# A change to a kernel

A Trainium2 kernel in raw Bass. Each change is traced through the code before it is run; then its result is given, and at the end why.

## The inputs

From the reference program:

~~~python
kernel_name = 'mk_macaron_d1_jaxref_r8_591c04'
~~~

The reference program's inputs, by name, type and shape:

~~~text
L0_attn_x: float32 [4, 512, 128]
L0_attn_Wa: float32 [128, 16]
L0_attn_ba: float32 [16]
L0_attn_We: float32 [128, 16]
L0_attn_be: float32 [16]
L0_attn_Wi: float32 [128, 128]
L0_attn_Wo: float32 [128, 128]
L0_attn_Wv: float32 [128, 128]
L0_attn_Wout: float32 [128, 128]
L0_attn_chi: float32 [16]
L0_attn_beta_p: float32 [16]
L0_attn_iv_p: float32 [16]
L0_attn_ov_p: float32 [16]
L0_ffn_gate_w: float32 [128, 8]
L0_ffn_Wg: float32 [8, 128, 256]
L0_ffn_Wu: float32 [8, 128, 256]
L0_ffn_Wd: float32 [8, 256, 128]
~~~

## The kernel

This version passes the check below. Parts that the changes do not touch are left out, as marked.

~~~python
import math
from contextlib import ExitStack
import concourse.bass as bass
from concourse import mybir
P = 128
F32 = mybir.dt.float32
F32R = mybir.dt.float32r
F16 = mybir.dt.float16
BF16 = mybir.dt.bfloat16
U32 = mybir.dt.uint32
I32 = mybir.dt.int32
ALU = mybir.AluOpType
ACT = mybir.ActivationFunctionType
AX = mybir.AxisListType
LOWEST = -3.0e38
LN_EPS = 1e-5
SUM_EPS = 1e-8
class Steps:
    def __init__(self, eng, sem, turn=0, per=0):
        self.eng, self.sem, self.before, self.n, self.per = eng, sem, turn * per, 0, per
    def did(self, ins):
        self.n += 1
        ins.then_inc(self.sem, 1)
    def settle(self):
        self.eng.wait_ge(self.sem, self.before + self.n)
    def end_turn(self):
        assert self.n == self.per, (self.n, self.per)
def macaron_block(nc, x_in, Wa, ba, We, be, Wi, Wo, Wv, Wout, chi, beta_p, iv_p, ov_p, gate_w, Wg, Wu, Wd, out):
    B, S, D = x_in.shape
    H = Wa.shape[1]
    DH = D // H
    E, _, I = Wg.shape
    K = max(1, int(S / E * 2))
    C = S // P
    CL = C // 2
    T = B * C
    BE = B * E
    MI = I // P
    G = 4
    HG = H // G
    PAIRS = HG // 2
    VW = 32
    SCORE_SCALE = 1.0 / math.sqrt(DH)
    assert D == P and K == P and S == 512 and DH == 8 and H == 16 and MI == 2 and E == 8 and BE == 32
    with ExitStack() as ctx:
        def sb(name, shape, dt=F32):
            return ctx.enter_context(nc.sbuf_tensor(name, shape, dt))
        def sem(name):
            return ctx.enter_context(nc.semaphore(name))
# ... lines 50 to 70 left out
        xnT = sb("xnT", [P, B, S])
# ... lines 72 to 91 left out
        slot = sb("slot", [P, C, BE], F16)
# ... lines 93 to 108 left out
        q_stack = sb("q_stack", [P, G, PAIRS, S], F32R)
        k_stack = sb("k_stack", [P, G, HG, S], F32R)
        v_ext = sb("v_ext", [P, G, C, HG, VW])
        neg_max = sb("neg_max", [P, G, C, HG])
        max_rows = sb("max_rows", [HG, 2, S], F32R)
# ... lines 114 to 125 left out
        wy_lo = part_hi[:].rearrange("p u q (b d) -> p u (q b) d", d=D)[:, :, B:2 * B]
        place = q_stack[:].rearrange("p (u b) q s -> p u (b q) s", u=2)
        moeT = combined[:].rearrange("p (b c) d -> p b (c d)", b=B)
        w_rot = sb("w_rot", [P, D])
        hp = sb("hp", [P, 16])
        row_i = sb("row_i", [P, 2], I32)
        parts_dram = nc.dram_tensor("parts_dram", [2, B, H, DH, 4, S], F32, kind="Internal").ap()
        zero_rows_dram = nc.dram_tensor("zero_rows_dram", [PAIRS, S], F32, kind="Internal").ap()
        ps = ctx.enter_context(nc.psum_tensor("ps", [P, 8, 512], F32))
# ... lines 135 to 143 left out
        def by(n, name):
            return [sem(f"{name}{i}") for i in range(n)]
        dve_norm, var_ready, std_ready = by(3, "dve_norm"), by(3, "var_ready"), by(3, "std_ready")
        xn_ready, xn_turned, xnT_ready = by(3, "xn_ready"), by(3, "xn_turned"), by(3, "xnT_ready")
        pool_halves, halves_ready = by(2, "pool_halves"), by(2, "halves_ready")
        logits_ready, dve_route, shifted_ready = by(2, "logits_ready"), by(2, "dve_route"), by(2, "shifted_ready")
# ... lines 150 to 167 left out
        qk_projected, qk_hi_ready, qk_lo_ready = sem("qk_projected"), sem("qk_hi_ready"), sem("qk_lo_ready")
        hi_stored, lo_stored = ([by(2, f"{name}_stored{u}_") for u in range(2)] for name in ("hi", "lo"))
        vae_projected, vae_ready = sem("vae_projected"), sem("vae_ready")
        gate_exp_ready, gate_one_ready, gates_ready = sem("gate_exp_ready"), sem("gate_one_ready"), sem("gates_ready")
        swap_ready, wout_swapped, dve_rot, act_rot, rot_ready = (
            sem("swap_ready"), sem("wout_swapped"), sem("dve_rot"), sem("act_rot"), sem("rot_ready"))
        stacks_loaded, max_rows_loaded = by(G, "stacks_loaded"), by(G, "max_rows_loaded")
        max_scores_ready = sem("max_scores_ready")
        max_taken = sem("max_taken")
        max_turned, max_rows_ready = sem("max_turned"), sem("max_rows_ready")
        scores_ready = sem("scores_ready")
        probs_ready = sem("probs_ready")
        probs_used = sem("probs_used")
        values_ready = sem("values_ready")
        heads_copied = sem("heads_copied")
        heads_turned = sem("heads_turned")
        dve_heads = sem("dve_heads")
        heads_normed = sem("heads_normed")
        combined_turned, combinedT_ready = sem("combined_turned"), sem("combinedT_ready")
        attention_out, x_attended = sem("attention_out"), sem("x_attended")
        head_starts = [(hidden_ready[l], MI) for l in range(2)] + [(weighted_ready[l], 1) for l in range(2)] + [
            (scatter_done[l], 2) for l in range(2)] + [
            (max_taken, 2), (scores_ready, 1), (probs_ready, 2), (probs_used, 2), (heads_copied, 1),
            (heads_turned, 2), (heads_normed, 1)]
        MAX_UNITS = HG * C
        EXP_UNITS = HG * 2
        TURN_BANK, OUT_BANK = (0, 0, 0, 4), (1, 1, 1, 5)
        NORM_AT = 13
        def after(i, o, per, more=0):
            return i * (2 * per) + (per * o + more)
        block = ctx.enter_context(nc.Block())
        @block.sync
        def _(sp):
            for b in range(B):
                sp.dma_start(x[:, b * C:(b + 1) * C, :], x_in[b].rearrange("(c p) d -> p c d", p=P)).then_inc(x_loaded[b], 16)
            sp.dma_start(gate_sb[:], gate_w).then_inc(gate_loaded, 16)
            def load_expert(l, e, u):
                sp.dma_start(wg_sb[:, u:u + 1, :], Wg.rearrange("e d i -> d e i")[:, bass.ds(e, 1), :]).then_inc(expert_loaded[l][u], 16)
                sp.dma_start(wu_sb[:, u:u + 1, :], Wu.rearrange("e d i -> d e i")[:, bass.ds(e, 1), :]).then_inc(expert_loaded[l][u], 16)
                sp.dma_start(wd_sb[:, u:u + 1], Wd.rearrange("e (m p) d -> p e m d", p=P)[:, bass.ds(e, 1)]).then_inc(expert_loaded[l][u], 16)
            load_expert(0, 0, 0)
            load_expert(0, 1, 1)
            for dst, src in ((wi_sb[:], Wi), (wo_sb[:], Wo), (wvae_sb[:, 0:D], Wv), (wvae_sb[:, D:D + H], Wa),
                             (wvae_sb[:, D + H:], We), (wout_sb[:], Wout),
                             (bias_row[:, D:D + H], ba.rearrange("(a h) -> a h", a=1).broadcast_to([P, H])),
# ... lines 213 to 217 left out
            def load_experts(l):
                with sp.Fori(1, E // 2) as i:
                    for u in range(2):
                        sp.wait_ge(down_done[l], 2 * i + (u - 1))
                        load_expert(l, 2 * i + u, u)
            load_experts(0)
            sp.wait_ge(consts_made, 7)
            sp.dma_start(zero_rows_dram, zeros[0:PAIRS].bitcast(F32).rearrange("p (a t) -> p a t", a=1).broadcast_to([PAIRS, 2, S // 2])).then_inc(zero_rows_stored, 16)
            def store_parts(b):
                for qk in range(2):
                    blocks = parts_dram[qk, b].rearrange("h d (m n) t -> m n (h d) t", m=2)
                    for half, (parts, ready, stored) in enumerate(((part_hi, qk_hi_ready, hi_stored), (part_lo, qk_lo_ready, lo_stored))):
                        sp.wait_ge(ready, 2 * b + qk + 1)
                        twice = blocks[half] if qk == 0 else blocks[:, half]
                        sp.dma_start(twice.rearrange("n r t -> r n t"),
                                     parts[:, b % 2, qk, :].bitcast(F32).unsqueeze(1).broadcast_to([P, 2, S])).then_inc(stored[b % 2][qk], 16)
            def load_stacks(b, g):
                for qk in range(2):
                    rows = parts_dram[qk].rearrange("b (g pp jj) d a t -> g jj b (d a) pp t", g=G, pp=PAIRS)
                    for jj in range(2):
                        at = slice(64 * jj, 64 * jj + 4 * DH)
                        stack = q_stack[at, g] if qk == 0 else k_stack[at, g].rearrange("r (pp jj) t -> r jj pp t", jj=2)[:, jj]
                        sp.dma_start(stack.bitcast(F32), rows[g, jj, bass.ds(b, 1)].squeeze(0)).then_inc(stacks_loaded[g], 16)
            def clear_max_rows(g):
                for jj in range(2):
                    sp.dma_start(q_stack[64 * jj + 4 * DH:64 * jj + 4 * DH + 1, g].bitcast(F32), zero_rows_dram).then_inc(stacks_loaded[g], 16)
            def load_max_rows(n, g):
                sp.wait_ge(max_rows_ready, n + 1)
                for jj in range(2):
                    sp.dma_start(q_stack[64 * jj + 32:64 * jj + 33, g].bitcast(F32),
                                 max_rows[2 * jj:2 * jj + 2, g % 2, :].bitcast(F32)).then_inc(max_rows_loaded[g], 16)
            sp.wait_ge(scattered[0], B)
            sp.wait_ge(zero_rows_stored, 16)
            sp.wait_ge(attention_consts, 3)
            for g in range(G):
                clear_max_rows(g)
            store_parts(0)
            store_parts(1)
            for g in range(G):
                for qk in range(2):
                    sp.wait_ge(hi_stored[0][qk], 16)
                    sp.wait_ge(lo_stored[0][qk], 16)
                load_stacks(0, g)
                if g < 2:
                    store_parts(2 + g)
            load_max_rows(0, 0)
            for u in range(2):
                for qk in range(2):
                    sp.wait_ge(hi_stored[u][qk], 16 * B // 2)
                    sp.wait_ge(lo_stored[u][qk], 16 * B // 2)
            load_max_rows(1, 1)
            with sp.Fori(0, B - 1) as b:
                for step in range(1, G + 1):
                    n = b * G + step
                    sp.wait_ge(scores_ready, n * EXP_UNITS + 1)
                    clear_max_rows((step + 3) % G)
                    load_stacks(b + 1, (step + 3) % G)
                    load_max_rows(n + 1, (step + 1) % G)
            for step in range(1, G - 1):
                load_max_rows((B - 1) * G + step + 1, step + 1)
            sp.wait_ge(down_done[0], E)
            load_expert(1, 0, 0)
            load_expert(1, 1, 1)
            load_experts(1)
            for b in range(B):
                sp.wait_ge(x_added[1], b + 1)
                sp.dma_start(out[b].rearrange("(c p) d -> p c d", p=P), x[:, b * C:(b + 1) * C, :]).then_inc(out_stored, 16)
            sp.wait_ge(out_stored, 16 * B)
        @block.gpsimd
        def _(pool):
# ... lines 288 to 307 left out
            def attention_constants():
                nc.gpsimd.memset(bias_row[:, 0:D], 0.0).then_inc(pool_consts, 1)
                nc.gpsimd.memset(v_ext[:], 0.0).then_inc(pool_consts, 1)
                nc.gpsimd.memset(k_stack[:].bitcast(F32), 0.0).then_inc(pool_consts, 1)
                pool.wait_ge(pool_consts, 5)
                nc.gpsimd.memset(v_ext[:, :, :, :, DH + 1:DH + 2], 1.0).then_inc(attention_consts, 1)
                for jj in range(2):
                    pool.wait_ge(attention_consts, 1 + jj)
                    ones_rows = k_stack[64 * jj + 4 * DH:64 * jj + 4 * DH + 1].rearrange("r g (pp jj) t -> r g jj pp t", jj=2)[:, :, jj]
                    nc.gpsimd.memset(ones_rows.bitcast(F32), 1.0).then_inc(attention_consts, 1)
            def halves(l):
                for b in range(B):
                    t = slice(b * C, (b + 1) * C)
                    pool.wait_ge(xn_ready[2 * l], C * (b + 1))
                    nc.gpsimd.tensor_copy(xn_hi[:, t], xn[:, t]).then_inc(pool_halves[l], 1)
                    pool.wait_ge(pool_halves[l], b + 1)
                    nc.gpsimd.tensor_tensor(xn_lo[:, t], xn[:, t], xn_hi[:, t], ALU.subtract).then_inc(halves_ready[l], 1)
# ... lines 325 to 347 left out
            def extend_values(b):
                for g in range(G):
                    if not isinstance(b, int):
                        pool.wait_ge(probs_used, b * (2 * G) + (2 * (g - G) + 4))
                    heads = slice(g * HG, (g + 1) * HG)
                    ex = expression[:, bass.ds(b * C, C), heads].unsqueeze(3)
                    v = vae[:, bass.ds(b * C, C), g * HG * DH:(g + 1) * HG * DH].rearrange("p c (j d) -> p c j d", d=DH)
                    nc.gpsimd.tensor_tensor(v_ext[:, g, :, :, 0:DH], v, ex.broadcast_to([P, C, HG, DH]), ALU.mult).then_inc(values_ready, 1)
                    nc.gpsimd.tensor_copy(v_ext[:, g, :, :, DH:DH + 1], ex).then_inc(values_ready, 1)
            extend_values(0)
# ... lines 358 to 362 left out
        def _(act):
            def root(n, b):
                t = slice(b * C, (b + 1) * C)
                act.wait_ge(var_ready[n], b + 1)
                nc.scalar.activation(std[:, t], mean_var[:, t, 1], ACT.Sqrt).then_inc(std_ready[n], 1)
            def copy_xnT(n, b):
                act.wait_ge(xn_turned[n], b + 1)
                nc.scalar.copy(xnT[:, b, :], ps[:, b, :]).then_inc(xnT_ready[n], 1)
            def rotation():
                act.wait_ge(attn_weights_loaded, 16 * 12)
                nc.scalar.activation(hp[:, 0:3], head_params[:, 0:3], ACT.Exp, scale=-1.0).then_inc(act_rot, 1)
                nc.scalar.activation(hp[:, 3:4], head_params[:, 3:4], ACT.Tanh).then_inc(act_rot, 1)
                act.wait_ge(rot_ready, 1)
                nc.scalar.activation(hp[:, 10:12], hp[:, 8:10], ACT.Sin).then_inc(act_rot, 1)
            def route(l):
                act.wait_ge(shifted_ready[l], 1)
                nc.scalar.activation(expo[:], shifted[:], ACT.Exp).then_inc(exp_ready[l], 1)
                if l == 0:
                    rotation()
                for n in range(2 * B):
                    b, first = n // 2, 4 * (n % 2)
                    act.wait_ge(gathered[l], b + 1)
                    nc.scalar.copy(picked[:, first:first + 4, b, :],
                                   ps[:, 4 + n % 4, :].rearrange("p (e s) -> p e s", e=4)).then_inc(picked_ready[l], 1)
            def experts(l):
                def silus(i, o):
                    for m in range(MI):
                        act.wait_ge(gate_up_done[l], after(i, o, 2 * MI, 2 * m + 1))
                        act.wait_ge(hidden_ready[l], after(i, o, MI, m + 1))
                        nc.scalar.activation(silu[:, m, :], ps[:, 4 + 2 * m, :], ACT.Silu).then_inc(silu_ready[l], 1)
                def copy_down(i, o):
                    act.wait_ge(down_done[l], after(i, o, 1, 1))
                    nc.scalar.copy(down_out[:], ps[:, 6, :]).then_inc(down_copied[l], 1)
                silus(0, 0)
                with act.Fori(0, E // 2 - 1) as i:
                    for o in (1, 2):
                        copy_down(i, o - 1)
                        silus(i, o)
                copy_down(0, E - 2)
                silus(0, E - 1)
                copy_down(0, E - 1)
                for b in range(B):
                    act.wait_ge(scattered[l], b + 1)
                    nc.scalar.mul(moeT[:, b, :], ps[:, b, :], 0.5).then_inc(moeT_ready[l], 1)
            root(0, 0)
            for b in range(B):
                if b < B - 1:
                    root(0, b + 1)
                copy_xnT(0, b)
            route(0)
            experts(0)
            def copy_qk_hi(b):
                for qk in range(2):
                    act.wait_ge(qk_projected, 2 * b + qk + 1)
                    if b >= 2:
                        act.wait_ge(hi_stored[b % 2][qk], 16 * (b // 2))
                    nc.scalar.copy(part_hi[:, b % 2, qk, :], ps[:, 4 + qk, :]).then_inc(qk_hi_ready, 1)
            root(1, 0)
            root(1, 1)
            copy_xnT(1, 0)
            root(1, 2)
            copy_qk_hi(0)
            copy_xnT(1, 1)
            root(1, 3)
            copy_xnT(1, 2)
            copy_qk_hi(1)
            copy_xnT(1, 3)
            copy_qk_hi(2)
            copy_qk_hi(3)
            act.wait_ge(vae_ready, T // 2)
            nc.scalar.activation(gate_exp, vae[:, :, D:], ACT.Exp, scale=-1.0).then_inc(gate_exp_ready, 1)
            def copy_max_rows(n, slot):
                act.wait_ge(max_turned, n + 1)
                nc.scalar.copy(max_rows[:, slot, :], ps[0:HG, 7, :]).then_inc(max_rows_ready, 1)
            copy_max_rows(0, 0)
            def copy_heads(n, slot):
                act.wait_ge(probs_used, n * 2 + 4)
                act.wait_ge(heads_turned, n + 1)
                nc.scalar.copy(heads_out[:, slot, :], ps[:, 6, :]).then_inc(heads_copied, 1)
            def attend(n, g, has_before, has_next):
                for k in range(EXP_UNITS):
                    banks = slice(2 + 2 * (k % 2), 4 + 2 * (k % 2))
                    act.wait_ge(scores_ready, n * EXP_UNITS + (k + 2))
                    act.wait_ge(probs_used, n * 2 + (k // 4 + 1))
                    nc.scalar.activation(probs[:, k].rearrange("p c s -> p (c s)"), ps[:, banks, :].rearrange("p c s -> p (c s)"),
                                         ACT.Exp, scale=SCORE_SCALE).then_inc(probs_ready, 1)
                    if k == 1 and has_next:
                        copy_max_rows(n + 1, (g + 1) % 2)
                    if k == 3 and has_before:
                        copy_heads(n - 1, (g - 1) % 2)
            attend(0, 0, False, True)
            with act.Fori(0, B - 1) as b:
                for step in range(1, G + 1):
                    attend(b * G + step, step % G, True, True)
# ... lines 457 to 469 left out
        def _(dve):
            def norm_stats(n, b, steps):
                tiles = range(b * C, (b + 1) * C)
                for t in tiles:
                    steps.did(nc.vector.bn_stats(out=stats[:, t, :], in_=x[:, t, :]))
                steps.settle()
                for t in tiles:
                    steps.did(nc.vector.bn_aggr(out=mean_var[:, t, :], in_=stats[:, t, :]))
                steps.settle()
                v = mean_var[:, b * C:(b + 1) * C, 1]
                nc.vector.tensor_scalar(v, v, LN_EPS, None, ALU.add).then_inc(var_ready[n], 1)
            def norm_apply(n, b, steps):
                t0 = slice(b * C, (b + 1) * C)
                dve.wait_ge(std_ready[n], b + 1)
                steps.did(nc.vector.reciprocal(rstd[:, t0], std[:, t0]))
                steps.settle()
                for t in range(b * C, (b + 1) * C):
                    nc.vector.tensor_scalar(xn[:, t, :], x[:, t, :], mean_var[:, t, 0:1], rstd[:, t:t + 1],
                                            ALU.subtract, ALU.mult).then_inc(xn_ready[n], 1)
            def rotation_angles(steps):
# ... lines 490 to 493 left out
                for s in range(2):
                    nc.vector.tensor_copy(swapped[:, :, s], straight[:, :, 1 - s]).then_inc(swap_ready, 1)
                steps.did(nc.vector.tensor_scalar(row_i[:, 1:2], row_i[:, 0:1], 4, None, ALU.bitwise_and))
                dve.wait_ge(act_rot, 2)
                steps.did(nc.vector.tensor_scalar(hp[:, 0:3], hp[:, 0:3], 1.0, None, ALU.add))
                steps.settle()
                steps.did(nc.vector.tensor_scalar(hp[:, 15:16], row_i[:, 1:2], -0.5, 1.0, ALU.mult, ALU.add))
# ... lines 501 to 506 left out
                steps.settle()
                nc.vector.tensor_scalar(hp[:, 9:10], hp[:, 7:8], math.pi / 2, None, ALU.add).then_inc(rot_ready, 1)
            def rotation_rows(steps):
                steps.did(nc.vector.tensor_tensor(hp[:, 12:13], hp[:, 5:6], hp[:, 6:7], ALU.mult))
# ... lines 511 to 523 left out
            def route(l):
# ... lines 525 to 577 left out
                steps.settle()
                nc.vector.scalar_tensor_tensor(out=slot[:], in0=slot_before[:], scalar=1.0, in1=taken[:],
                                               op0=ALU.add, op1=ALU.mult).then_inc(slot_ready[l], 1)
                dve.wait_ge(slot_ready[l], 1)
                for b in range(B):
                    for c in range(C):
                        nc.vector.tensor_tensor(pick[:, b, c], slot_row[:].unsqueeze(1).broadcast_to([P, E, K]),
                                                slot[:, c, b * E:(b + 1) * E].unsqueeze(2).broadcast_to([P, E, K]),
                                                ALU.is_equal).then_inc(pick_ready[l], 1)
                dve.wait_ge(facts_gathered[l], 1)
                facts_by_slot = ps[:, 1, 0:5 * BE].rearrange("p (r w) -> p r w", w=5)
                nc.vector.tensor_reduce(indexT[:].rearrange("p b e -> p (b e)"), facts_by_slot[:, :, 0:2], AX.X, ALU.add).then_inc(slot_facts_ready[l], 1)
                nc.vector.tensor_reduce(gateT[:].rearrange("p b e -> p (b e)"), facts_by_slot[:, :, 2:5], AX.X, ALU.add).then_inc(slot_facts_ready[l], 1)
            def experts(l):
                def make_place(i, o):
                    u = o % 2
                    dve.wait_ge(scatter_done[l], after(i, o, 1, 1))
                    for b in range(B):
                        nc.vector.tensor_scalar(place[:, u, b, :], token_row[:], indexT[:, b, bass.ds(2 * i + o, 1)], None,
                                                ALU.is_equal).then_inc(place_ready[l], 1)
                def gate_times_up(i, o):
                    u = o % 2
                    for m in range(MI):
                        dve.wait_ge(silu_ready[l], after(i, o, MI, m + 1))
                        dve.wait_ge(gate_up_done[l], after(i, o, 2 * MI, 2 * m + 2))
                        nc.vector.tensor_tensor(hidden[:, u, m, :], silu[:, m, :], ps[:, 5 - m, :], ALU.mult).then_inc(hidden_ready[l], 1)
                def weigh(i, o, before=True):
                    u = o % 2
                    dve.wait_ge(down_turned[l], after(i, o, 1, 1))
                    if before:
                        dve.wait_ge(scatter_ready[l], after(i, o, 2))
                    nc.vector.tensor_tensor(weighted[:], ps[:, 7, :].rearrange("p (b d) -> p b d", b=B),
                                            gateT[:, :, bass.ds(2 * i + o, 1)].broadcast_to([P, B, D]), ALU.mult).then_inc(weighted_ready[l], 1)
                    dve.wait_ge(weighted_ready[l], after(i, o, 1, 2))
                    dve.wait_ge(scatter_done[l], after(i, o, 1, 1))
                    nc.vector.tensor_copy(wy_hi[:, u], weighted[:]).then_inc(scatter_ready[l], 1)
                    dve.wait_ge(scatter_ready[l], after(i, o, 2, 1))
                    nc.vector.tensor_tensor(wy_lo[:, u], weighted[:], wy_hi[:, u].bitcast(F32), ALU.subtract).then_inc(scatter_ready[l], 1)
                gate_times_up(0, 0)
                dve.wait_ge(slot_facts_ready[l], 2)
                make_place(0, 0)
                gate_times_up(0, 1)
                weigh(0, 0, before=False)
                make_place(0, 1)
                with dve.Fori(0, E // 2 - 1) as i:
                    for o in (2, 3):
                        gate_times_up(i, o)
                        weigh(i, o - 1)
                        make_place(i, o)
                weigh(0, E - 1)
            def add_moe(l, b):
                dve.wait_ge(moe_turned[l], b + 1)
                xs = x[:, b * C:(b + 1) * C, :].rearrange("p c d -> p (c d)")
                nc.vector.tensor_tensor(xs, xs, ps[:, 4 + b, :], ALU.add).then_inc(x_added[l], 1)
            def take_max(n, g, u):
                col, qt = u // C, u % C
                dve.wait_ge(max_scores_ready, n * MAX_UNITS + (u + 1))
                nc.vector.tensor_reduce(neg_max[:, g, qt, col:col + 1], ps[:, u % 2, :], AX.X, ALU.max, negate=True).then_inc(max_taken, 1)
            def take_maxima(n):
                for u in range(MAX_UNITS):
                    take_max(n, n, u)
            steps = Steps(dve, dve_norm[0])
            for b in range(B):
                dve.wait_ge(x_loaded[b], 16)
                norm_stats(0, b, steps)
                if b > 0:
                    norm_apply(0, b - 1, steps)
            norm_apply(0, B - 1, steps)
            route(0)
            experts(0)
            def split_qk_lo(b):
                for qk in range(2):
                    dve.wait_ge(qk_hi_ready, 2 * b + qk + 1)
                    if b >= 2:
                        dve.wait_ge(lo_stored[b % 2][qk], 16 * (b // 2))
                    nc.vector.tensor_tensor(part_lo[:, b % 2, qk, :], ps[:, 4 + qk, :], part_hi[:, b % 2, qk, :].bitcast(F32),
                                            ALU.subtract).then_inc(qk_lo_ready, 1)
            def add_bias(b):
                for w in range(2):
                    n = 2 * b + w
                    dve.wait_ge(vae_projected, n + 1)
                    nc.vector.tensor_tensor(vae[:, 2 * n:2 * n + 2, :], ps[:, 6 + w, 0:2 * (D + 2 * H)].rearrange("p (t f) -> p t f", t=2),
                                            bias_row[:].unsqueeze(1).broadcast_to([P, 2, D + 2 * H]), ALU.add).then_inc(vae_ready, 1)
            steps = Steps(dve, dve_norm[1])
            for b in range(B):
                add_moe(0, b)
                dve.wait_ge(x_added[0], b + 1)
                norm_stats(1, b, steps)
                if b > 0:
                    norm_apply(1, b - 1, steps)
            split_qk_lo(0)
            norm_apply(1, B - 1, steps)
            dve.wait_ge(attention_consts, 3)
            add_bias(0)
            for b in range(1, B):
                split_qk_lo(b)
                add_bias(b)
            take_maxima(0)
            dve.wait_ge(gate_exp_ready, 1)
            nc.vector.tensor_scalar(gate_one, gate_exp, 1.0, None, ALU.add).then_inc(gate_one_ready, 1)
            dve.wait_ge(gate_one_ready, 1)
            nc.vector.reciprocal(expression[:], gate_one[:, :, H:]).then_inc(gates_ready, 1)
            nc.vector.tensor_scalar(z_weight[:], gate_one[:, :, 0:H], SUM_EPS, None, ALU.mult).then_inc(gates_ready, 1)
            dve.wait_ge(gates_ready, 2)
            def norm_heads(b, g, steps, between=lambda: None):
                n = b * G + g
                dve.wait_ge(heads_turned, n + 3)
                o = ps[:, 7, :].rearrange("p (c j w) -> p c j w", c=C, j=HG)
                zw = z_weight[:, bass.ds(b * C, C), g * HG:(g + 1) * HG]
                steps.did(nc.vector.tensor_tensor(den_a[:], o[:, :, :, DH + 1], zw, ALU.mult))
                between()
                steps.settle()
                steps.did(nc.vector.tensor_tensor(den_b[:], o[:, :, :, DH], den_a[:], ALU.add))
                between()
                steps.settle()
                steps.did(nc.vector.reciprocal(den_r[:], den_b[:]))
                between()
                steps.settle()
                dst = combined[:, bass.ds(b * C, C), g * HG * DH:(g + 1) * HG * DH].rearrange("p c (j d) -> p c j d", j=HG)
                nc.vector.tensor_tensor(dst, o[:, :, :, 0:DH], den_r[:].unsqueeze(3).broadcast_to([P, C, HG, DH]),
                                        ALU.mult).then_inc(heads_normed, 1)
            def attend(b, step, steps, has_max):
                n = b * G + step
                units = iter(range(MAX_UNITS) if has_max else ())
                def take(count):
                    for _ in range(count):
                        u = next(units, None)
                        if u is not None:
                            take_max(n + 2, (step + 2) % G, u)
                take(NORM_AT)
                if step > 0:
                    norm_heads(b, step - 1, steps, lambda: take(1))
                take(MAX_UNITS)
            take_maxima(1)
            attend(0, 0, None, True)
            with dve.Fori(0, B - 1) as b:
                steps = Steps(dve, dve_heads, b, 3 * G)
# ... lines 715 to 717 left out
            def copy_combined(b):
                dve.wait_ge(combined_turned, b + 1)
                nc.vector.tensor_copy(combinedT[:, b, :], ps[:, TURN_BANK[b], :]).then_inc(combinedT_ready, 1)
            def add_attention(b):
                dve.wait_ge(attention_out, b + 1)
                xs = x[:, b * C:(b + 1) * C, :].rearrange("p c d -> p (c d)")
                nc.vector.tensor_tensor(xs, xs, ps[:, OUT_BANK[b], :], ALU.add).then_inc(x_attended, 1)
                dve.wait_ge(x_attended, b + 1)
                norm_stats(2, b, norm_steps)
# ... lines 727 to 749 left out
        def _(pe):
            def chunk(c):
                return slice(c * P, (c + 1) * P)
            def turn_xn(n, b):
                for c in range(C):
                    pe.wait_ge(xn_ready[n], C * b + c + 1)
                    last = nc.tensor.transpose(ps[:, b, chunk(c)], xn[:, C * b + c, :], ident[:])
                last.then_inc(xn_turned[n], 1)
            def logits(l, b):
                pe.wait_ge(xnT_ready[2 * l], b + 1)
                for c in range(C):
                    col = ((c % CL * 2 + c // CL) * B + b) * E
                    last = nc.tensor.matmul(ps[:, 4, col:col + E], xnT[:, b, chunk(c)], gate_sb[:], start=True, stop=True)
                last.then_inc(logits_ready[l], 1)
            def route(l):
# ... lines 765 to 768 left out
                if l == 0:
                    pe.wait_ge(swap_ready, 2)
                    pe.wait_ge(attn_weights_loaded, 16 * 12)
                    nc.tensor.matmul(ps[:, 7, 0:D], swap_rows[:], wout_sb[:], start=True, stop=True).then_inc(wout_swapped, 1)
                pe.wait_ge(threshold_ready[l], 1)
                nc.tensor.transpose(ps[:, 6, 0:BE], threshold_row[:], ident[0:BE, 0:BE]).then_inc(threshold_turned[l], 1)
                pe.wait_ge(consts_made, 7)
                pe.wait_ge(marks_ready[l], 4)
# ... lines 777 to 803 left out
            def experts(l):
                pe.wait_ge(picked_ready[l], 2 * B)
                def gate_up(i, o):
                    u = o % 2
                    pe.wait_ge(expert_loaded[l][u], 48 * i + 48 * (o // 2) + 48)
                    rhs = picked[:, bass.ds(2 * i + o, 1)].rearrange("p e b s -> p (e b s)")
                    for m in range(MI):
                        cols = slice(m * P, (m + 1) * P)
                        if m == 1 and o > 0:
                            pe.wait_ge(down_copied[l], after(i, o, 1))
                        nc.tensor.matmul(ps[:, 4 + 2 * m, :], wg_sb[:, u, cols], rhs, start=True, stop=True).then_inc(gate_up_done[l], 1)
                        if m == 1:
                            pe.wait_ge(silu_ready[l], after(i, o, MI, 1))
                        nc.tensor.matmul(ps[:, 5 - m, :], wu_sb[:, u, cols], rhs, start=True, stop=True).then_inc(gate_up_done[l], 1)
                def down(i, o):
                    u = o % 2
                    pe.wait_ge(hidden_ready[l], after(i, o, MI, 2 * MI))
                    for m in range(MI):
                        last = nc.tensor.matmul(ps[:, 6, :], wd_sb[:, u, m, :], hidden[:, u, m, :], start=(m == 0), stop=(m == MI - 1))
                    last.then_inc(down_done[l], 1)
                def turn_down(i, o):
                    pe.wait_ge(down_copied[l], after(i, o, 1, 1))
                    pe.wait_ge(weighted_ready[l], after(i, o, 1, 1))
                    for b in range(B):
                        last = nc.tensor.transpose(ps[:, 7, chunk(b)], down_out[:, chunk(b)], ident[:])
                    last.then_inc(down_turned[l], 1)
                def scatter(i, o, final):
                    u = o % 2
                    pe.wait_ge(place_ready[l], after(i, o, B, B))
                    pe.wait_ge(scatter_ready[l], after(i, o, 2, 2))
                    for b in range(B):
                        nc.tensor.matmul(ps[:, b, :], wy_hi[:, u, b, :], place[:, u, b, :], start=False, stop=False, skip_group_check=True)
                        last = nc.tensor.matmul(ps[:, b, :], wy_lo[:, u, b, :], place[:, u, b, :], start=False, stop=final, skip_group_check=True)
                        if final:
                            last.then_inc(scattered[l], 1)
                    if not final:
                        last.then_inc(scatter_done[l], 1)
                gate_up(0, 0)
                pe.wait_ge(slot_facts_ready[l], 2)
                for b in range(B):
                    nc.tensor.matmul(ps[:, b, :], zeros[:, 0:P], zeros[:], start=True, stop=True)
                down(0, 0)
                gate_up(0, 1)
# ... lines 847 to 858 left out
                for b in range(B):
                    pe.wait_ge(moeT_ready[l], b + 1)
                    for c in range(C):
                        last = nc.tensor.transpose(ps[:, 4 + b, chunk(c)], moeT[:, b, chunk(c)], ident[:])
                    last.then_inc(moe_turned[l], 1)
            pe.wait_ge(ident_made, 1)
            turn_xn(0, 0)
            pe.wait_ge(gate_loaded, 16)
            for b in range(1, B):
                turn_xn(0, b)
                logits(0, b - 1)
            logits(0, B - 1)
            route(0)
            experts(0)
            def project_qk(b):
                pe.wait_ge(xnT_ready[1], b + 1)
                if b == 0:
                    pe.wait_ge(x_added[0], 2)
                for qk, w in enumerate((wi_sb, wo_sb)):
                    if b > 0:
                        pe.wait_ge(qk_lo_ready, 2 * (b - 1) + qk + 1)
                    nc.tensor.matmul(ps[:, 4 + qk, :], w[:], xnT[:, b, :], start=True, stop=True).then_inc(qk_projected, 1)
            def project_vae(b):
                if b == 0:
                    pe.wait_ge(x_added[0], B)
                for w in range(2):
                    if b > 0:
                        pe.wait_ge(vae_ready, 2 * (b - 1) + w + 1)
                    for c in range(2):
                        f = slice(c * (D + 2 * H), (c + 1) * (D + 2 * H))
                        last = nc.tensor.matmul(ps[:, 6 + w, f], xnT[:, b, chunk(2 * w + c)], wvae_sb[:], start=True, stop=True)
                    last.then_inc(vae_projected, 1)
            turn_xn(1, 0)
            project_qk(0)
            turn_xn(1, 1)
            turn_xn(1, 2)
            project_vae(0)
            project_qk(1)
            project_vae(1)
            turn_xn(1, 3)
            for b in (2, 3):
                project_qk(b)
                project_vae(b)
            def max_scores(n, g, u):
                col, qt = u // C, u % C
                jj, pp = col // 2, col % 2
                pe.wait_ge(max_taken, n * MAX_UNITS + (u + 1))
                nc.tensor.matmul(ps[:, u % 2, :], q_stack[:, g, pp, chunk(qt)], k_stack[:, g, 2 * pp + jj, :],
                                 start=True, stop=True).then_inc(max_scores_ready, 1)
            def turn_max(n, g, normed):
                pe.wait_ge(max_taken, n * MAX_UNITS + (MAX_UNITS + 2))
                if normed is not None:
                    pe.wait_ge(heads_normed, normed)
                for qt in range(C):
                    last = nc.tensor.transpose(ps[0:HG, 7, chunk(qt)], neg_max[:, g, qt, :], ident[:])
                last.then_inc(max_turned, 1)
            def scores(n, g, k):
                cp, j = k // 4, k % 4
                pe.wait_ge(probs_ready, n * EXP_UNITS + (k + 1))
                for cc in range(2):
                    last = nc.tensor.matmul(ps[:, 2 + 2 * (k % 2) + cc, :], k_stack[:, g, j, chunk(2 * cp + cc)], q_stack[:, g, j // 2, :],
                                            start=True, stop=True)
                last.then_inc(scores_ready, 1)
                return last
            def products(n, g, cp, cc):
                pe.wait_ge(probs_ready, n * EXP_UNITS + (4 * cp + 4 + 2))
                if cp == 0 and cc == 0:
                    pe.wait_ge(values_ready, 2 * n + 2)
                    pe.wait_ge(heads_copied, n + 1)
                for j in range(HG):
                    last = nc.tensor.matmul(ps[32 * j:32 * j + 32, 6, :], v_ext[:, g, 2 * cp + cc, j, :], probs[:, 4 * cp + j, cc, :],
                                            start=(cp == 0 and cc == 0), stop=(cp == 1 and cc == 1))
                if cc == 1:
                    last.then_inc(probs_used, 1)
            def turn_heads(n, g, rows):
                pe.wait_ge(heads_copied, n + 2)
                pe.wait_ge(max_rows_ready, rows)
                pe.wait_ge(heads_normed, n + 1)
                for qt in range(C):
                    last = nc.tensor.transpose(ps[:, 7, chunk(qt)], heads_out[:, g % 2, chunk(qt)], ident[:])
                last.then_inc(heads_turned, 1)
            def attend(b, step, first=False, last_batch=False):
                g, n = step % G, b * G + step
                pe.wait_ge(max_rows_loaded[g], (b + step // G) * 32 + 32)
                has_max = not last_batch or step < 2
                if has_max:
                    pe.wait_ge(stacks_loaded[(g + 2) % G], (b + (step + 2) // G) * 96 + 96)
                has_next = not last_batch or step < G - 1
                for k in range(EXP_UNITS):
                    scores(n, g, k)
                    if has_max:
                        max_scores(n + 2, (g + 2) % G, 2 * k)
                    if k == 0 and has_next:
                        turn_max(n + 1, (g + 1) % G, None if first else n)
                    if last_batch and step > 1:
                        done = 2 * (step - 2) + k // 4
                        if k % 4 == 0 and done < B - 1:
                            turn_combined(done)
                        if k % 4 == 2 and done < B - 1:
                            project_out(done)
                    if not first and k in (1, 3):
                        products(n - 1, (g - 1) % G, 1, k // 2)
                    if k in (5, 7):
                        products(n, g, 0, k // 2 - 2)
                    if not first and k == 6:
                        turn_heads(n - 1, g - 1, n + (2 if has_next else 1))
                    if has_max:
                        max_scores(n + 2, (g + 2) % G, 2 * k + 1)
            for n in range(2):
                pe.wait_ge(stacks_loaded[n], 96)
                for u in range(MAX_UNITS):
                    max_scores(n, n, u)
                if n == 0:
                    pe.wait_ge(vae_ready, 2 * B)
                    turn_max(0, 0, None)
            pe.wait_ge(qk_lo_ready, 2 * B)
            attend(0, 0, first=True)
            with pe.Fori(0, B - 1) as b:
                for step in range(1, G + 1):
                    attend(b, step)
            def turn_combined(b):
                pe.wait_ge(heads_normed, G * (b + 1) + 1)
                if 0 < b < B - 1:
                    pe.wait_ge(combinedT_ready, b)
                for c in range(C):
                    last = nc.tensor.transpose(ps[:, TURN_BANK[b], chunk(c)], combined[:, C * b + c, :], ident[:])
                last.then_inc(combined_turned, 1)
            def project_out(b):
                pe.wait_ge(combinedT_ready, b + 1)
                if 0 < b < B - 1:
                    pe.wait_ge(x_attended, b)
                for c in range(C):
                    last = nc.tensor.matmul(ps[:, OUT_BANK[b], chunk(c)], combinedT[:, b, chunk(c)], w_rot[:], start=True, stop=True)
                last.then_inc(attention_out, 1)
            for step in range(1, G):
# ... lines 994 to 1010 left out
_INS = ["L0_attn_x", "L0_attn_Wa", "L0_attn_ba", "L0_attn_We", "L0_attn_be", "L0_attn_Wi", "L0_attn_Wo", "L0_attn_Wv",
        "L0_attn_Wout", "L0_attn_chi", "L0_attn_beta_p", "L0_attn_iv_p", "L0_attn_ov_p", "L0_ffn_gate_w", "L0_ffn_Wg",
        "L0_ffn_Wu", "L0_ffn_Wd"]
_OUTS = [((4, 512, 128), "float32")]
def kernel(**inputs):
# ... lines 1016 to 1021 left out
    for name in _INS:
        a = _np.ascontiguousarray(inputs[name])
        arrays[f"in_{name}_dram"] = a
        args.append(nc.dram_tensor(f"in_{name}_dram", a.shape, _mybir.dt.from_np(a.dtype), kind="ExternalInput").ap())
    for i, (shape, dtype) in enumerate(_OUTS):
        dt = _mybir.dt.from_np(_np.dtype(dtype))
        args.append(nc.dram_tensor(f"out_{i}_dram", shape, dt, kind="ExternalOutput").ap())
# ... lines 1029 to 1033 left out
~~~

## The check

Each version is built for the chip and then run in the instruction-level simulator with its race detector on. The run must end, and the outputs must be finite and agree with the reference within bounds. A version can fail by a data race, a semaphore race, a deadlock, NaN or inf, wrong values, a read of memory that it has not written, or a refusal by the build. The simulator fills memory that was never written with NaN and refuses most reads of bytes that still belong to an earlier tile.

## Change 1, to the kernel above

~~~diff
--- before.py
+++ after.py
@@ -252,20 +252,21 @@
             for g in range(G):
                 clear_max_rows(g)
             store_parts(0)
+            for qk in range(2):
+                sp.wait_ge(hi_stored[0][qk], 16)
+                sp.wait_ge(lo_stored[0][qk], 16)
+            load_stacks(0, 0)
             store_parts(1)
-            for g in range(G):
-                for qk in range(2):
-                    sp.wait_ge(hi_stored[0][qk], 16)
-                    sp.wait_ge(lo_stored[0][qk], 16)
+            for g in range(1, G):
                 load_stacks(0, g)
-                if g < 2:
-                    store_parts(2 + g)
             load_max_rows(0, 0)
+            store_parts(2)
+            store_parts(3)
+            load_max_rows(1, 1)
             for u in range(2):
                 for qk in range(2):
                     sp.wait_ge(hi_stored[u][qk], 16 * B // 2)
                     sp.wait_ge(lo_stored[u][qk], 16 * B // 2)
-            load_max_rows(1, 1)
             with sp.Fori(0, B - 1) as b:
                 for step in range(1, G + 1):
                     n = b * G + step
@@ -417,6 +418,9 @@
                     if b >= 2:
                         act.wait_ge(hi_stored[b % 2][qk], 16 * (b // 2))
                     nc.scalar.copy(part_hi[:, b % 2, qk, :], ps[:, 4 + qk, :]).then_inc(qk_hi_ready, 1)
+            def copy_max_rows(n, slot):
+                act.wait_ge(max_turned, n + 1)
+                nc.scalar.copy(max_rows[:, slot, :], ps[0:HG, 7, :]).then_inc(max_rows_ready, 1)
             root(1, 0)
             root(1, 1)
             copy_xnT(1, 0)
@@ -428,13 +432,10 @@
             copy_qk_hi(1)
             copy_xnT(1, 3)
             copy_qk_hi(2)
+            copy_max_rows(0, 0)
             copy_qk_hi(3)
             act.wait_ge(vae_ready, T // 2)
             nc.scalar.activation(gate_exp, vae[:, :, D:], ACT.Exp, scale=-1.0).then_inc(gate_exp_ready, 1)
-            def copy_max_rows(n, slot):
-                act.wait_ge(max_turned, n + 1)
-                nc.scalar.copy(max_rows[:, slot, :], ps[0:HG, 7, :]).then_inc(max_rows_ready, 1)
-            copy_max_rows(0, 0)
             def copy_heads(n, slot):
                 act.wait_ge(probs_used, n * 2 + 4)
                 act.wait_ge(heads_turned, n + 1)
@@ -669,10 +670,12 @@
             norm_apply(1, B - 1, steps)
             dve.wait_ge(attention_consts, 3)
             add_bias(0)
-            for b in range(1, B):
+            split_qk_lo(1)
+            add_bias(1)
+            take_maxima(0)
+            for b in (2, 3):
+                add_bias(b)
                 split_qk_lo(b)
-                add_bias(b)
-            take_maxima(0)
             dve.wait_ge(gate_exp_ready, 1)
             nc.vector.tensor_scalar(gate_one, gate_exp, 1.0, None, ALU.add).then_inc(gate_one_ready, 1)
             dve.wait_ge(gate_one_ready, 1)
@@ -884,6 +887,8 @@
                 for w in range(2):
                     if b > 0:
                         pe.wait_ge(vae_ready, 2 * (b - 1) + w + 1)
+                    if b == 3 and w == 1:
+                        pe.wait_ge(max_rows_ready, 1)
                     for c in range(2):
                         f = slice(c * (D + 2 * H), (c + 1) * (D + 2 * H))
                         last = nc.tensor.matmul(ps[:, 6 + w, f], xnT[:, b, chunk(2 * w + c)], wvae_sb[:], start=True, stop=True)
@@ -896,9 +901,8 @@
             project_qk(1)
             project_vae(1)
             turn_xn(1, 3)
-            for b in (2, 3):
-                project_qk(b)
-                project_vae(b)
+            project_qk(2)
+            project_vae(2)
             def max_scores(n, g, u):
                 col, qt = u // C, u % C
                 jj, pp = col // 2, col % 2
@@ -964,13 +968,17 @@
                         turn_heads(n - 1, g - 1, n + (2 if has_next else 1))
                     if has_max:
                         max_scores(n + 2, (g + 2) % G, 2 * k + 1)
-            for n in range(2):
+            def first_maxima(n):
                 pe.wait_ge(stacks_loaded[n], 96)
                 for u in range(MAX_UNITS):
                     max_scores(n, n, u)
-                if n == 0:
-                    pe.wait_ge(vae_ready, 2 * B)
-                    turn_max(0, 0, None)
+            first_maxima(0)
+            pe.wait_ge(vae_ready, 2 * 3)
+            turn_max(0, 0, None)
+            project_vae(3)
+            project_qk(3)
+            first_maxima(1)
+            pe.wait_ge(vae_ready, 2 * B)
             pe.wait_ge(qk_lo_ready, 2 * B)
             attend(0, 0, first=True)
             with pe.Fori(0, B - 1) as b:
~~~

### Trace

1. Hunks in order.
   - SP: `load_stacks(0, 0)` moves ahead of `store_parts(1)`. `store_parts(2)` and `store_parts(3)` follow `load_max_rows(0, 0)`. `load_max_rows(1, 1)` precedes the final `hi_stored`/`lo_stored` waits. These touch `parts_dram`, `q_stack`, `k_stack` and `stacks_loaded`.
   - ACT: the `copy_max_rows` definition moves up, and `copy_max_rows(0, 0)` now sits between `copy_qk_hi(2)` and `copy_qk_hi(3)` (bank 7, `max_rows`).
   - DVE: `take_maxima(0)` now follows `add_bias(1)`. For b = 2, 3, `add_bias` comes before `split_qk_lo`.
   - PE `project_vae`: a new wait `max_rows_ready >= 1` for b = 3, w = 1.
   - PE: the (2, 3) loop shrinks to b = 2.
   - PE: `first_maxima(0)`, `vae_ready >= 6`, `turn_max(0, 0, None)`, `project_vae(3)`, `project_qk(3)`, `first_maxima(1)`, then `vae_ready >= 8`.

2. SP, first load. `stacks_loaded[0]` receives 2 x 16 from `clear_max_rows(0)` and 4 x 16 from `load_stacks(0, 0)`, which is 96 and matches `pe.wait_ge(stacks_loaded[n], 96)`. The load reads batch 0 of `parts_dram`. The four waits for 16 on `hi_stored[0]` and `lo_stored[0]` cover all 16 engine increments of each store. The Trainium skill's DMA page says that the full count means all data landed. `store_parts(1)` writes batch 1, so the reads of batch 0 for g = 1..3 do not meet it. `q_stack` also serves as `place`, and `sp.wait_ge(scattered[0], B)` still stands ahead.

3. Can SP stop for ever at `load_max_rows(0, 0)`? It needs `max_rows_ready >= 1`, hence ACT's copy, hence `max_turned >= 1`, hence `first_maxima(0)`. That needs only `stacks_loaded[0]`, already issued. Next, `store_parts(2)` needs `qk_hi_ready` 5 and 6 and `qk_lo_ready` 5 and 6.
   ACT's `copy_qk_hi(2)` needs `qk_projected` 5 and 6 from PE's `project_qk(2)`, which runs before `first_maxima(0)`, and `hi_stored[0] >= 16`, supplied by batch 0. No cycle forms.

4. DVE against PE. PE issues max score u = 0 at `max_taken >= 1` and u = 1 at 2, both from the head start of 2. u = 2 waits for 3, the first real take; u = 15 waits for 16. DVE reaches `take_maxima(0)` after `split_qk_lo(1)` and `add_bias(1)`, whose producers `project_qk(1)` and `project_vae(1)` are earlier on PE. After 16 takes the count is 18, which `turn_max` requires. `add_bias(2)` then raises `vae_ready` to 6, fed by `project_vae(2)`. This closes without a hang.

5. PSUM banks of the early maxima. Banks 0 and 1 held `turn_xn(1, 0)` and `turn_xn(1, 1)`. `project_qk(2)` waits for `xnT_ready[1] >= 3`, so ACT has finished reading both. Bank 7 was read by `add_bias(2)`, closed by `vae_ready >= 6` before `turn_max`. ACT then reads bank 7, and `project_vae(3)` with w = 1 waits for `max_rows_ready >= 1`. Bank 6 for w = 0 is freed by `vae_ready >= 5`.

6. The operands of `project_vae(3)`. Its body reads `xnT[:, b, chunk(2 * w + c)]`, so w = 0 reads `xnT[:, 3, 0:256]`. The writer is ACT: `nc.scalar.copy(xnT[:, b, :], ps[:, b, :]).then_inc(xnT_ready[n], 1)` in `copy_xnT(1, 3)`, which raises `xnT_ready[1]` to 4. Who waits for 4? `project_vae` has no `xnT_ready` wait. The only one is in `project_qk`: `pe.wait_ge(xnT_ready[1], b + 1)`. Before the change `project_qk(3)` came first on PE and covered `project_vae(3)`. Now `project_vae(3)` comes first, and PE has seen only value 3, from `project_qk(2)`.

7. Could another wait carry that order indirectly? ACT's order is `copy_xnT(1, 2)`, `copy_qk_hi(1)`, `copy_xnT(1, 3)`, `copy_qk_hi(2)`, `copy_max_rows(0, 0)`. An edge must start at `copy_xnT(1, 3)` or later on ACT and reach PE before w = 0.
   - `vae_ready >= 6`: DVE has passed `split_qk_lo(1)`, which waits for `qk_hi_ready` 3 and 4. Those are increments of `copy_qk_hi(1)`, before the write. `split_qk_lo(2)`, which would wait for 5, now stands after `add_bias(2)`, and PE does not wait for it here.
   - `max_taken >= 18`: DVE takes, with no later ACT wait.
   - `stacks_loaded[0] >= 96`: SP has waited for `qk_hi_ready` 1 and 2, `qk_lo_ready` 1 and 2 and the batch 0 stores. What all of these carry from ACT is earlier than the write.
   - `max_rows_ready >= 1`: this is later on ACT than the write, but it is guarded by `if b == 3 and w == 1`, so it protects only w = 1.

   No chain reaches the w = 0 matmuls. PE's own `turn_xn(1, 3)` is an ancestor of the ACT copy, not a successor.

8. Consequence. ACT writes `xnT[:, 3, :]` while PE may read `xnT[:, 3, 0:256]` for the first two chunks of batch 3. The architecture page of the Trainium skill says that engines run in parallel and synchronize only through semaphores. ACT will usually have finished long before, since PE must pass sixteen maxima that wait on DMAs. The value would then be right, but nothing orders the pair. The bytes were written in the first layer's use of `xnT`, so a read of unwritten memory is not the class.

9. Remaining places. `project_qk(3)` waits for `qk_lo_ready` 5 and 6. DVE's `split_qk_lo(2)` supplies them after `add_bias(2)`, with `lo_stored[0] >= 16` already met. Then `add_bias(3)` is fed by `project_vae(3)`, and `split_qk_lo(3)` by `project_qk(3)` and `copy_qk_hi(3)`. `first_maxima(1)` starts at `max_taken >= 17`, and its u = 2 waits for DVE's `take_maxima(1)`, reached after `gate_exp_ready`, which needs `vae_ready` 8. That is reachable.

10. `load_max_rows(1, 1)` waits for `max_rows_ready >= 2`, from ACT's `attend` at k = 1. PE's `attend(0, 0)` needs `max_rows_loaded[0] >= 32` and `stacks_loaded[2] >= 96`, both issued earlier by SP. `hi_stored[u]` and `lo_stored[u]` still total 32 each. The omitted parts of `route`, `experts` and the rotation functions are not needed for these orders.

11. Weighing. Progress, counts and PSUM banks close. The `xnT` read in `project_vae(3)` at w = 0 lost the wait that `project_qk(3)` supplied, and no transitive path replaces it. The missing order exists on every schedule, so the race detector is expected to report a data race on `xnT` between ACT's copy and PE's matmul, with no earlier fault.

Verdict before the run: it fails with a data race (chance of passing: 6 in 100).

### Result

The version failed with a data race.

~~~text
RaceCondition: Single-core race (core 0)
READ(xnT) without proper synchronization with prior op WRITE(xnT) which is Activation instruction #60, but this READ is only synchronized with Activation instructions through #59.
Prior Instruction I-701 : ACT TensorCopy wait:S[xn_turned1]>=4 out=[dt.float32@xnT_set+1536:[[2048, 128], [1, 512]]] in=[dt.float32@ps_set+1536:[[4096, 128], [1, 512]]]  update:S[xnT_ready1]++1
Current Instruction I-3209 :  PE Matmult wait:S[vae_ready]>=5 out=[dt.float32@ps_set+3072:[[4096, 128], [1, 160]]] in=[dt.float32@wvae_sb_set:[[160, 128], [1, 160]], dt.float32@xnT_set+1536:[[2048, 128], [1, 128]]] start_tensor_calc=True stop_tensor_calc=True tile_size=(128, 128) tile_position=(0, 0) 
~~~

## Trying a fix

Steps 6 and 7 found this fault. ACT I-701, #60, writes `xnT` at offset 1536, batch 3; PE I-3209 reads it after `vae_ready` 5, ordered only through #59. `project_vae` needs its own `xnT_ready[1]` wait for `b + 1`; `project_qk(3)` can stay later.

~~~diff
--- before.py
+++ after.py
@@ -883,4 +883,5 @@
                     nc.tensor.matmul(ps[:, 4 + qk, :], w[:], xnT[:, b, :], start=True, stop=True).then_inc(qk_projected, 1)
             def project_vae(b):
+                pe.wait_ge(xnT_ready[1], b + 1)
                 if b == 0:
                     pe.wait_ge(x_added[0], B)
~~~

For b = 3 the wait for 4 orders PE after `copy_xnT(1, 3)`, for both values of w. ACT needs only `turn_xn(1, 3)`, which PE issues before `project_qk(2)`, so no cycle forms. For b = 0 to 2, `project_qk(b)` has already waited for the same count. No semaphore total changes. The remaining risk is a second race that the first one hid, perhaps in lines left out; the printed banks, stores and stack loads close, so a pass is likely. Chance of passing: 92 in 100.

The patched version passed the check.

The run confirms that `pe.wait_ge(xnT_ready[1], b + 1)` cures the race and that the race hid no second fault that the check finds; the patched version was not run on a chip. The wait repeats an existing one for b = 0 to 2, gives up no part of the change, and leaves no other place to mend in the printed code. The forecast's "ACT needs only `turn_xn(1, 3)`" is false: ACT's queue also passes `copy_qk_hi(1)` first, fed by the earlier `project_qk(1)`.

## Why change 1 failed

The deciding rule is in the Trainium skill's architecture page: engines run in parallel and only semaphores order them, so unsynced access to the same memory is a real hazard. Before the change `project_qk(3)` ran first on PE, and its wait for 4 protected `project_vae(3)` as well. A chip is exposed too: a late ACT copy would leave PE reading layer-0 data. The long maxima phase makes that unlikely; not run.

The trace in hindsight. Steps 6 and 7 decided it: they named the lost wait, the w = 0 gap and the missing indirect path. Step 3 is false in "That needs only `stacks_loaded[0]`": `first_maxima(0)` also waits on `max_taken`, up to 16, and `turn_max` needs `max_taken` 18 and `vae_ready` 6; step 4 supplied these, so no hang follows. The patched version keeps the whole reordering, and its pass bears out the trace's finding that progress, counts and PSUM banks close. The conclusion does not rest on left-out lines.

To carry over. When calls that share an input are reordered on one engine, check whether the call now first carries its own wait for that input or had inherited it from the call now behind it. A wait guarded for a later trip, here w == 1, does not protect the earlier one.
